# A change to a kernel

A Trainium2 kernel in raw Bass for eight cores. Each change is traced through the code before it is run; then its result is given, and at the end why.

## The inputs

From the reference program:

~~~python
kernel_name = 'mk_decoder_preln_d2_seqx_r2_6e9c13'
~~~

The reference program's inputs, by name, type and shape, before any split over the cores:

~~~text
x: float32 [8, 100, 512]
ctx_768: float32 [8, 722, 384]
L0_attn_time_decay: float32 [512]
L0_attn_time_first: float32 [512]
L0_attn_w_tk: float32 [512, 512]
L0_attn_w_tv: float32 [512, 512]
L0_attn_w_tr: float32 [512, 512]
L0_attn_w_ck: float32 [512, 2048]
L0_attn_w_cv: float32 [2048, 512]
L0_attn_w_cr: float32 [512, 512]
L0_attn_ln1_g: float32 [512]
L0_attn_ln1_b: float32 [512]
L0_attn_ln2_g: float32 [512]
L0_attn_ln2_b: float32 [512]
L0_attn_mix_k: float32 [1, 1, 512]
L0_attn_mix_v: float32 [1, 1, 512]
L0_attn_mix_r: float32 [1, 1, 512]
L0_attn_cmix_k: float32 [1, 1, 512]
L0_attn_cmix_r: float32 [1, 1, 512]
L0_xattn_Wq: float32 [512, 512]
L0_xattn_bq: float32 [512]
L0_xattn_Wk: float32 [384, 512]
L0_xattn_bk: float32 [512]
L0_xattn_Wv: float32 [384, 512]
L0_xattn_bv: float32 [512]
L0_xattn_Wo: float32 [512, 512]
L0_xattn_bo: float32 [512]
L0_ffn_centroids: float32 [8, 512]
L0_ffn_W1: float32 [8, 512, 2048]
L0_ffn_b1: float32 [8, 2048]
L0_ffn_W2: float32 [8, 2048, 512]
L0_ffn_b2: float32 [8, 512]
L1_attn_weight_q: float32 [512, 512]
L1_attn_weight_k: float32 [512, 512]
L1_attn_weight_v: float32 [512, 512]
L1_attn_theta: float32 [512]
L1_xattn_Wq: float32 [512, 1024]
L1_xattn_Wk: float32 [384, 1024]
L1_xattn_Wv: float32 [384, 1024]
L1_xattn_Wo: float32 [1024, 512]
L1_xattn_bo: float32 [512]
L1_ffn_qweights: int32 [6, 512, 512]
L1_ffn_scales: float32 [6, 512, 32]
L1_ffn_biases: float32 [6, 512]
L1_ffn_lora_a: float32 [6, 32, 512]
L1_ffn_lora_b: float32 [6, 512, 32]
L1_ffn_ln_gamma: float32 [3, 512]
L1_ffn_ln_beta: float32 [3, 512]
~~~

## The kernel

This version passes the check below. Parts that the changes do not touch are left out, as marked.

~~~python
from contextlib import ExitStack
import concourse.bass as bass
from concourse import mybir
from concourse.alu_op_type import AluOpType as ALU
F32, F32R, I32 = mybir.dt.float32, mybir.dt.float32r, mybir.dt.int32
ACT = mybir.ActivationFunctionType
AX = mybir.AxisListType
CORES = 8
P = 128
B, S, C = 8, 100, 512
KC = C // P
NKV, CKV = 722, 384
# ... lines 13 to 20 left out
NJ = FF // C
# ... lines 22 to 35 left out
def mlp_order(experts):
    n, lag = experts * NJ, 2 if experts == 1 else 3
    order = [(0, s) for s in range(lag)]
    for s in range(n):
        if s + lag < n:
            order.append((0, s + lag))
        order.append((1, s))
    return order
def stream():
    blocks = [("w", n) for n in ("w_tk", "w_tv", "w_tr")] + [("kv", "Wk"), ("kv", "Wv")]
# ... lines 46 to 49 left out
    blocks += [("kv", "xWk0"), ("w", "rq"), ("w", "rk"), ("w", "rv")]
    blocks += [("kv", "xWk1"), ("kv", "xWv0"), ("kv", "xWv1")]
# ... lines 52 to 56 left out
AT = {b: i for i, b in enumerate(STREAM)}
def places():
    at = [b % RING for b in range(len(STREAM))]
    after = [b - RING for b in range(len(STREAM))]
    mlp = [AT["w", ("L0", second, s)] for second, s in mlp_order(1)]
    cr, wq, wo = (AT["w", n] for n in ("w_cr", "Wq", "Wo"))
    owners = [AT["w", "w_tk"], AT["w", "w_tv"], AT["w", "w_tr"], AT["kv", "Wk"], mlp[0], mlp[1], cr, mlp[2], mlp[3], mlp[4],
              mlp[5], mlp[6], AT["kv", "Wv"], mlp[7], wq, wo]
    for b, owner in enumerate(owners, RING):
        after[b] = owner
# ... lines 67 to 80 left out
        self.eng, self.sem, self.n = eng, sem, 0
# ... lines 82 to 86 left out
class Core:
    def __init__(self, nc, ctx, d):
        self.nc, self.d, self.ctx = nc, d, ctx
        self.sems = {}
        self.ps = ctx.enter_context(nc.psum_tensor("ps", [P, 8, 512], F32))
# ... lines 92 to 103 left out
        self.xt = sb("xt", [P, KC, S])
# ... lines 105 to 128 left out
    def sem(self, name):
        if name not in self.sems:
            self.sems[name] = self.ctx.enter_context(self.nc.semaphore(name))
        return self.sems[name]
# ... lines 133 to 138 left out
    def load_block(self, sp, b):
# ... lines 140 to 142 left out
        sem, d = self.load[PLACE[b]], self.d
        if kind == "w":
            sp.dma_start(self.slot(b), d["w"][d["w_at"][what]].rearrange("p (k n) -> p k n", n=C)).then_inc(sem, 16)
        elif kind == "kv":
            sp.dma_start(self.slot(b)[:, 0:KX], d["kv"][d["kv_at"][what]].rearrange("p (k n) -> p k n", n=C)).then_inc(sem, 16)
# ... lines 148 to 168 left out
def keep_warm(m, pe, bank, n):
    for _ in range(n):
        pe.matmul(m.ps[:, bank, 0:P], m.ident[:, :], m.ident[:, :], start=True, stop=True)
def to_channels(m, pe, src, bank, chunks=KC):
    for k in range(chunks):
        last = pe.transpose(m.ps[:, bank, k * S:(k + 1) * S], src[:, k * P:(k + 1) * P], m.ident[0:S, 0:S])
    return last
def turned(m, bank, chunks=KC):
    return m.ps[:, bank, 0:chunks * S].rearrange("p (k s) -> p k s", s=S)
def linear_channels(m, pe, b, src, bank):
    m.wait_block(pe, b)
    for c in range(KC):
        for k in range(KC):
            last = pe.matmul(m.ps[:, bank, c * S:(c + 1) * S], m.slot(b)[:, k, c * P:(c + 1) * P], src[:, k, :],
                             start=k == 0, stop=k == KC - 1)
    return last
def linear_tokens(m, pe, b, src, bank, start=True, stop=True):
    m.wait_block(pe, b)
    for k in range(KC):
        last = pe.matmul(m.ps[0:S, bank, :], src[:, k, :], m.slot(b)[:, k, :], start=start and k == 0, stop=stop and k == KC - 1)
# ... lines 189 to 196 left out
class TimeMix:
# ... lines 198 to 205 left out
    def tensor(self, pe, beside):
        m = self.m
        pe.wait_ge(m.sem("const_load"), 16)
        keep_warm(m, pe, 7, 8)
        pe.wait_ge(m.sem("tm_norm"), 1)
        to_channels(m, pe, m.xn, 3).then_inc(m.sem("tm_turn"), 1)
        keep_warm(m, pe, 7, 12)
        for i, b in enumerate(self.blocks):
            if i == 2:
                beside()
            pe.wait_ge(m.sem("tm_mixed"), KC * (i + 1))
            linear_channels(m, pe, b, self.a[:, i], i).then_inc(m.sem("tm_mm"), 1)
# ... lines 218 to 223 left out
    def scalar(self, act, beside):
        m = self.m
        beside(0)
        act.wait_ge(m.sem("tm_k"), 1)
        for c in range(KC):
            act.activation(self.a[:, 0, c], self.k[:, c], ACT.Identity, bias=m.col("time_first", c)
                           ).then_inc(m.sem("tm_first"), 1)
        act.wait_ge(m.sem("wkv_diff"), 1)
        act.activation(self.t[:, :, :, :], self.t[:, :, :, :], ACT.Exp).then_inc(m.sem("wkv_exp"), 1)
        act.wait_ge(m.sem("tm_mm"), 2)
        act.activation(self.v[:, :, :], turned(m, 1), ACT.Copy).then_inc(m.sem("tm_v"), 1)
        beside(1)
        act.wait_ge(m.sem("wkv_diff"), 2)
        act.activation(self.qq[:, :, :], self.qq[:, :, :], ACT.Ln).then_inc(m.sem("wkv_exp"), 1)
        beside(2)
        act.wait_ge(m.sem("wkv_diff"), 3)
        act.activation(self.t[:, :, :, :], self.t[:, :, :, :], ACT.Exp).then_inc(m.sem("wkv_exp"), 1)
        act.wait_ge(m.sem("tm_mm"), 3)
        act.activation(self.r[:, :, :], turned(m, 2), ACT.Exp, scale=-1.0).then_inc(m.sem("tm_v"), 1)
        beside(3)
        act.wait_ge(m.sem("wkv_diff"), 4)
        act.activation(self.f[:, :, :, :], self.f[:, :, :, :], ACT.Exp).then_inc(m.sem("wkv_exp"), 1)
        beside(4)
    def vector(self, dve, own):
# ... lines 248 to 265 left out
        dve.tensor_copy(k_[:, :, :], turned(m, 0)).then_inc(m.sem("tm_k"), 1)
# ... lines 267 to 320 left out
class WideMLP:
    A_BANK, T_BANK, Y_BANK = 0, 2, 4
    def __init__(self, m, name, experts, pairs, bufs, relu, plain=None):
# ... lines 324 to 327 left out
        self.lag = 2 if relu else 3
# ... lines 329 to 334 left out
    def sem(self, n):
        return self.m.sem(f"{self.name}_{n}")
# ... lines 337 to 346 left out
    def high(self, act, i, part=slice(0, KC)):
# ... lines 348 to 352 left out
        ins = act.activation(self.pair(i)[:, 0, part], m.slot(self.raw[i])[:, part], ACT.Copy)
# ... lines 354 to 360 left out
    def product(self, pe, bank, src, i, start, stop):
        if i < self.whole:
            return linear_tokens(self.m, pe, self.raw[i], self.plain, bank, start, stop)
# ... lines 364 to 367 left out
        if i == 0:
            return self.first_product(pe, bank, src, w)
        for k in range(KC):
            for a, b in ((0, 0), (1, 0), (0, 1)):
                last = pe.matmul(self.m.ps[0:S, bank, :], src[:, a, k, :], w[:, b, k, :], start=start and k == 0 and a == b,
                                 stop=stop and k == KC - 1 and b == 1)
        return last
    def first_product(self, pe, bank, src, w):
        pe.wait_ge(self.sem("x_high"), 1)
        for a, b in ((0, 0), (0, 1), (1, 0)):
# ... lines 378 to 381 left out
            for k in range(KC):
                last = pe.matmul(self.m.ps[0:S, bank, :], src[:, a, k, :], w[:, b, k, :], start=k == 0 and a == b,
                                 stop=k == KC - 1 and a == 1)
        return last
    def tensor(self, pe, beside):
        m, n = self.m, self.n
        for s in range(-2, n + self.lag - 2):
            if s + 2 < n:
                t = s + 2
                if t >= 2:
                    pe.wait_ge(self.sem("evac"), t - 1)
                self.product(pe, self.A_BANK + t % 2, m.xp, self.index[0, t], True, True).then_inc(self.sem("a_mm"), 1)
            if 0 <= s + 1 < n:
                t = s + 1
                pe.wait_ge(self.sem("evac"), t + 1)
                if t >= 2:
                    pe.wait_ge(self.sem("hb"), t - 1)
                to_channels(m, pe, self.hs[:, t % 2], self.T_BANK + t % 2).then_inc(self.sem("turn"), 1)
            beside(s)
            b = s - self.lag + 2
            if b >= 0:
                e, j = divmod(b, NJ)
                pe.wait_ge(self.sem("h_low"), b + 1)
                if j == 0 and e >= 2:
                    pe.wait_ge(self.sem("y"), e - 1)
                self.product(pe, self.Y_BANK + e % 2, self.hp[:, b % 2], self.index[1, b], j == 0, j == NJ - 1
                             ).then_inc(self.sem("b_mm"), 1)
    def evac(self, act, t):
# ... lines 410 to 413 left out
        act.activation(self.hs[:, t % 2], m.ps[0:S, self.A_BANK + t % 2, :], ACT.Relu if self.relu else ACT.Copy
                       ).then_inc(self.sem("evac"), 1)
    def activate(self, act, t):
# ... lines 417 to 419 left out
        if self.relu:
            act.wait_ge(self.sem("turn"), t + 1)
            act.activation(self.hb[:, t % 2], turned(m, self.T_BANK + t % 2), ACT.Square).then_inc(self.sem("hb"), 1)
# ... lines 423 to 427 left out
    def round(self, act, t):
# ... lines 429 to 431 left out
        if t in self.fast:
            ins = act.activation(self.hp[:, t % 2, 0], self.hidden(t), ACT.Copy)
# ... lines 434 to 442 left out
    def scalar(self, act):
        n = self.n
        blocks = len(self.order)
        done = PAIRS
        for s in range(-2, n):
            if s >= -1 and s not in (0, 1) and done < blocks:
                self.high(act, done)
                done += 1
            if s >= 0 and s not in self.fast:
                self.round(act, s)
            if s + 2 < n:
                self.evac(act, s + 2)
            if s >= -1 and done < blocks:
                self.high(act, done)
                done += 1
            if 0 <= s + 1 < n:
                self.activate(act, s + 1)
    def vector(self, dve, finish, beside):
# ... lines 461 to 463 left out
        def bias(t):
# ... lines 465 to 467 left out
            dve.tensor_tensor(self.hb[:, t % 2], turned(m, self.T_BANK + t % 2), spread(m.col("b1", t * KC, KC)),
# ... lines 469 to 495 left out
def split_tokens_scalar(m, act, src, ready, name):
    act.wait_ge(*ready)
    act.activation(m.xp[:, 0], src, ACT.Copy).then_inc(m.sem(f"{name}_x_high"), 1)
# ... lines 499 to 502 left out
    def scalar(self, act, gate):
        self.high(act, 2)
        self.high(act, 3)
        self.evac(act, 0)
        self.high(act, 4)
        self.evac(act, 1)
        self.activate(act, 0)
        gate()
        self.evac(act, 2)
        self.high(act, 5)
        self.activate(act, 1)
        self.high(act, 6)
        self.evac(act, 3)
        self.activate(act, 2)
        self.high(act, 7)
        self.activate(act, 3)
# ... lines 519 to 540 left out
    def tensor(self, pe, ahead):
        m = self.m
        pe.wait_ge(m.sem("cm_norm"), 1)
        to_channels(m, pe, m.xn, 3).then_inc(m.sem("cm_turn"), 1)
        ahead(pe)
        def gate(s):
            if s != -1:
                return
            pe.wait_ge(m.sem("cm_mixed"), 2 * KC)
            linear_tokens(m, pe, self.cr, self.a[:, 2], self.GATE_BANK).then_inc(m.sem("cm_cr"), 1)
        pe.wait_ge(m.sem("cm_mixed"), KC)
        self.mlp.tensor(pe, gate)
    def scalar(self, act, ahead):
        m = self.m
        split_tokens_scalar(m, act, self.a[:, 1], (m.sem("cm_mixed"), KC), "L0")
        ahead()
        def gate():
            act.wait_ge(m.sem("cm_cr"), 1)
            act.wait_ge(m.sem("L0_x_low"), 1)
            act.activation(self.gate, m.ps[0:S, self.GATE_BANK, :], ACT.Exp, scale=-1.0).then_inc(m.sem("cm_exp"), 1)
        self.mlp.scalar(act, gate)
# ... lines 562 to 564 left out
        own(dve.tensor_tensor(m.x[:, :], m.x[:, :], m.u[:, :], ALU.add))
        dve.wait_ge(m.sem("cm_turn"), 1)
        for k in range(KC):
            own(dve.tensor_scalar(self.h[:, k, 1:], m.ps[:, 3, k * S:(k + 1) * S], m.col("ln2_g", k), m.col("ln2_b", k),
                                  ALU.mult, ALU.add))
        mix_tokens(m, dve, own, self.h, self.b[:, 0], [(self.a[:, 1 + i], n) for i, n in enumerate(("cmix_k", "cmix_r"))],
                   "cm_mixed")
        split_tokens_vector(m, dve, self.a[:, 1], "L0")
        def gate():
            dve.wait_ge(m.sem("cm_exp"), 1)
            own(dve.tensor_scalar(self.gate, self.gate, 1.0, None, ALU.add))
            own.settle()
            own(dve.reciprocal(self.gate, self.gate))
            own.settle()
        def finish(e):
            dve.wait_ge(m.sem("L0_b_mm"), NJ)
            own(dve.tensor_tensor(self.t[:, :], m.ps[0:S, WideMLP.Y_BANK, :], self.gate, ALU.mult))
            own.settle()
            own(dve.tensor_tensor(m.x[:, :], m.x[:, :], self.t[:, :], ALU.add))
            own.settle()
        self.mlp.vector(dve, finish, gate)
class KeysValues:
    def __init__(self, m, name, D, wk, wv, kt, vv, bias, banks, high=None):
        self.banks, self.highs = banks, high
        self.m, self.name, self.D, self.kt, self.vv, self.bias = m, name, D, kt, vv, bias
        self.w = wk + wv
        KG = 2 * KC
        self.groups = [("k", i, i, g) for i in range(len(wk)) for g in range(KG)]
        self.keys = len(self.groups)
        self.groups += [("v", i, len(wk) + i, r) for i in range(len(wv)) for r in range(KVC)]
        self.done = [max(g + 1 for g, group in enumerate(self.groups) if group[2] == b) for b in range(len(self.w))]
# ... lines 596 to 602 stand in the diff
        m = self.m
        m.wait_block(act, self.w[b])
        if b >= 2:
            act.wait_ge(m.sem(f"{self.name}_kv_mm"), self.done[b - 2])
        act.activation(self.highs[:, b % 2], m.slot(self.w[b])[:, 0:KX], ACT.Copy).then_inc(m.sem(f"{self.name}_w_high"), 1)
    def low(self, dve, b):
        m = self.m
        dve.wait_ge(m.sem(f"{self.name}_w_high"), b + 1)
        dve.tensor_tensor(m.ring_low[:, PLACE[self.w[b]], 0:KX], m.slot(self.w[b])[:, 0:KX], self.highs[:, b % 2].bitcast(F32),
                          ALU.subtract).then_inc(m.sem(f"{self.name}_w_low"), 1)
    def tensor(self, pe, lo, hi, chunks=(0, KX)):
        m = self.m
        if self.highs:
            pe.wait_ge(m.sem("ctx_low"), 2 * KX)
        else:
            pe.wait_ge(m.sem("ctx_load0"), 16)
# ... lines 619 to 627 stand in the diff
                passes = ((0, 0), (1, 0), (0, 1))
            else:
                m.wait_block(pe, self.w[b])
                if g >= KC:
                    pe.wait_ge(m.sem("ctx_load1"), 16)
                w, ctx = (m.slot(self.w[b]),), (m.ctx_t,)
                passes = ((0, 0),)
            for k in range(*chunks):
                for pw, pc in passes:
                    first, final = k == 0 and (pw, pc) == passes[0], k == KX - 1 and (pw, pc) == passes[-1]
                    if what == "k":
                        n, c = divmod(j, KC)
                        part = KPARTS[n]
                        last = pe.matmul(m.ps[:, bank, 0:part.stop - part.start], w[pw][:, k, c * P:(c + 1) * P], ctx[pc][:, k, part],
                                         start=first, stop=final)
                    else:
                        last = pe.matmul(m.ps[0:self.rows(j), bank, :], ctx[pc][:, k, j * P:j * P + self.rows(j)], w[pw][:, k, :],
                                         start=first, stop=final)
            if chunks[1] == KX:
                last.then_inc(m.sem(f"{self.name}_kv_mm"), 1)
    def scalar(self, act, lo, hi):
        m = self.m
# ... lines 650 to 656 stand in the diff
                to, of = self.kt[:, i * KC + c, part], m.ps[:, bank, 0:part.stop - part.start]
                if self.bias:
                    ins = act.activation(to, of, ACT.Identity, bias=m.col("bk", c))
                else:
                    ins = act.activation(to, of, ACT.Copy)
            else:
                if g == self.keys:
                    act.wait_ge(m.sem(f"{self.name}_pad"), 1)
                hs, n = C // self.D, self.rows(j)
                ins = act.activation(self.vv[0:n, j, i * hs:(i + 1) * hs, :],
                                     m.ps[0:n, bank, :].rearrange("p (h d) -> p h d", d=self.D), ACT.Copy)
            ins.then_inc(m.sem(f"{self.name}_kv"), 1)
    def vector_pad(self, dve):
        dve.memset(self.vv[:, KVC - 1], 0.0).then_inc(self.m.sem(f"{self.name}_pad"), 1)
class Attention:
    S_BANK, T_BANK, O_BANK, OUT_BANK = 0, 4, 7, 3
    N = H // 2
    TURNS = (slice(0, 5), slice(5, 10), slice(10, 2 * KVC))
    def __init__(self, m, name, D, kv, clip, bufs):
        self.m, self.name, self.D, self.kv, self.clip = m, name, D, kv, clip
        self.pr, self.pt, self.ot, self.qh = bufs
        self.slots = self.pr.shape[1]
        self.width = KPARTS[0].stop if clip else KH
        self.chunks = H * D // P
        self.early = 12 if clip else 14
    def sem(self, n):
        return self.m.sem(f"{self.name}_{n}")
    def head(self, p, j):
        return 4 * (p // 2) + p % 2 + 2 * j if self.clip else 2 * p + j
    def scores(self, j):
        b = self.S_BANK + 2 * j
# ... lines 688 to 699 left out
    def copied(self, p, b):
        if self.clip:
            return self.sem("pt_act"), 3 * p + b + 1
        return (self.sem("pt_dve"), p + 1) if b == 1 else (self.sem("pt_act"), 2 * p + b // 2 + 1)
    def ready(self):
        return self.sem("clip" if self.clip else "exp")
    def value_bank(self, p):
        last = p >= self.N - 2 if self.clip else p == self.N - 1
        return self.S_BANK if last else self.O_BANK
# ... lines 709 to 712 left out
    def tensor(self, pe, fill, project):
        m, D = self.m, self.D
        pe.wait_ge(m.sem("probs_pad"), 1)
        def score(p):
            c = p // 2 if self.clip else p
            pe.wait_ge(self.sem("q"), p + 1 if self.clip else p // KC + 1)
            if p >= 1:
                pe.wait_ge(self.sem("scores"), 2 * p)
            for n, part in enumerate((slice(0, self.width), slice(self.width, NKV))):
                for j in range(2):
                    rows = slice(j * P // 2, (j + 1) * P // 2)
                    last = pe.matmul(self.scores(j)[:, n, 0:part.stop - part.start], self.qh[rows, p, :], self.kv.kt[rows, c, part],
# ... lines 725 to 739 left out
        def out(p):
            for b in range(len(self.TURNS)):
                pe.wait_ge(*self.copied(p, b))
            if p == KC and not self.clip:
                pe.wait_ge(self.sem("half"), 1)
            at, c = (p % 2 * D, p // 2) if self.clip else (0, p % KC)
            for k in range(KVC):
                for j in range(2):
                    r = at + j * P // 2
                    last = pe.matmul(m.ps[r:r + D, self.value_bank(p), c * S:(c + 1) * S], self.kv.vv[:, k, self.head(p, j), :],
                                     self.pt[:, j * KVC + k, :], start=k == 0, stop=k == KVC - 1)
            last.then_inc(self.sem("o_mm"), 1)
        def values():
            pe.wait_ge(self.sem("kv"), len(self.kv.groups))
            pe.wait_ge(self.sem("pad"), 1)
        def spread_sums(n, lo, hi):
            pe.wait_ge(self.sem("rec"), n)
            if n == 1:
                pe.wait_ge(self.sem("scores"), H)
            else:
                pe.wait_ge(self.sem("spread"), -(-(self.chunks - 1) // KC))
            heads = P // D
            for c in range(lo, hi):
                for j in range(heads):
                    h = c * heads + j
                    last = pe.matmul(self.spread_at(c)[j * D:(j + 1) * D], m.rec[:, h:h + 1].to_broadcast([S, D]), m.ident[0:S, 0:S],
                                     start=True, stop=True)
            last.then_inc(self.sem("spread_mm"), 1)
        pe.wait_ge(self.sem("kv"), self.kv.keys)
        lag, N, most = (2 if self.clip else 1), self.N, self.chunks - 1
        if self.clip:
            fill(0)
        for i in range(N + lag - 1):
            if 1 <= i <= lag:
# ... lines 774 to 785 stand in the diff
        project(0, most - 1)
        spread_sums(2, most, most + 1)
        out(N - 1)
        project(most - 1, most + 1)
    def turned_bank(self, eng, p, b):
        part = self.TURNS[b]
        eng.wait_ge(self.sem("turn"), len(self.TURNS) * p + b + 1)
        return (self.pt[:, part, :].rearrange("p k s -> p (k s)"), self.m.ps[:, self.T_BANK + b, 0:(part.stop - part.start) * S])
    def scalar(self, act, extra=None):
        m = self.m
        def evac(p, b):
            to, of = self.turned_bank(act, p, b)
            act.activation(to, of, ACT.Copy).then_inc(self.sem("pt_act"), 1)
        def bounds(p):
            act.wait_ge(self.sem("scores"), 2 * p + 2)
            part = slice(self.slot(p, 0), self.slot(p, 0) + 2)
            act.activation(m.bound[:, part, 0], m.nmax[:, part, 0], ACT.Exp, bias=m.low_clamp[:, :]).then_inc(self.sem("bound"), 1)
        def exp(p, j):
            row = self.probs(p, j)
            if self.clip:
                act.activation(row, row, ACT.Exp, bias=self.nmax(p, j), scale=-1.0).then_inc(self.sem("exp"), 1)
            else:
                act.wait_ge(self.sem("scores"), 2 * p + j + 1)
                act.activation(row, row, ACT.Exp, bias=self.nmax(p, j), scale=-1.0, accum_out=self.sums(p, j)
                               ).then_inc(self.sem("exp"), 1)
        def spread_copy(n, lo, hi):
            act.wait_ge(self.sem("spread_mm"), n)
            act.activation(self.qh[:, lo:hi], self.spread_of(lo, hi), ACT.Copy).then_inc(self.sem("spread"), 1)
        lag, most = 2 if self.clip else 1, self.chunks - 1
        for i in range(self.N + lag):
            if i == self.N + lag - 1:
                for lo in range(0, most, KC):
                    spread_copy(1, lo, min(lo + KC, most))
            if self.clip:
                if i >= lag:
                    for b in range(3):
                        evac(i - lag, b)
# ... lines 823 to 826 left out
            else:
                if i < self.N:
                    exp(i, 0)
                if i >= lag:
                    evac(i - lag, 0)
                if i < self.N:
                    exp(i, 1)
                if i >= lag:
                    evac(i - lag, 2)
# ... lines 836 to 838 left out
    def vector(self, dve, own, extra=None):
        m = self.m
        def fetch(p, j):
# ... lines 842 to 844 left out
            least, op = (-CLAMP, ALU.max) if self.clip else (1.0, ALU.mult)
# ... lines 846 to 848 left out
        def clip(p, j):
            dve.wait_ge(self.sem("exp"), 2 * p + j + 1)
            row = self.probs(p, j)
            dve.tensor_scalar(row, row, m.bound[:, self.slot(p, j)], None, ALU.max, ALU.add, accum_out=self.sums(p, j)
                              ).then_inc(self.sem("clip"), 1)
# ... lines 854 to 859 left out
        def scale(n, pairs, lo, hi):
# ... lines 861 to 863 left out
            if hi <= KC and not self.clip:
                dve.wait_ge(self.sem("half"), 1)
                of = to
            else:
                of = turned(m, self.value_bank(pairs - 1))[:, lo % KC:lo % KC + hi - lo]
            ins = dve.tensor_tensor(to, of, self.qh[:, lo:hi], ALU.mult)
            if self.clip:
# ... lines 871 to 875 left out
        for i in range(N):
# ... lines 877 to 880 left out
            if self.clip:
                if i >= 1:
                    clip(i - 1, 0)
                    clip(i - 1, 1)
            else:
                if i == KC + 1:
                    dve.wait_ge(self.sem("o_mm"), KC)
                    dve.tensor_copy(self.ot[:, 0:KC], turned(m, self.O_BANK)).then_inc(self.sem("half"), 1)
# ... lines 889 to 892 left out
        if self.clip:
            clip(N - 1, 0)
            clip(N - 1, 1)
# ... lines 896 to 905 left out
class CrossAttention:
    def __init__(self, m, name, D, wq, wo, kv, biases, bufs):
        self.m, self.name, self.D, self.wq, self.wo, self.biases = m, name, D, wq, wo, biases
        self.core = Attention(m, name, D, kv, biases, bufs)
# ... lines 910 to 917 left out
    def sem(self, n):
        return self.m.sem(f"{self.name}_{n}")
    def tensor(self, pe, fill, beside_turn):
        m = self.m
        pe.wait_ge(self.sem("norm"), 1)
        to_channels(m, pe, m.xn, 3).then_inc(self.sem("x_turn"), 1)
        beside_turn()
        pe.wait_ge(self.sem("xt"), 1)
        for i, b in enumerate(self.wq):
            pe.wait_ge(self.sem("kv"), self.core.kv.last_use(self.q_banks[i]))
            linear_channels(m, pe, b, m.xt, self.q_banks[i]).then_inc(self.sem("q_mm"), 1)
        def project(lo, hi):
            for c in range(lo, hi):
                i, k = divmod(c, KC)
                b = self.wo[i]
                m.wait_block(pe, b)
                pe.wait_ge(self.sem("ot"), self.turns(c))
                last = pe.matmul(m.ps[0:S, Attention.OUT_BANK, :], self.ot[:, c, :], m.slot(b)[:, k, :], start=c == 0,
                                 stop=c == self.parts * KC - 1)
                if k == KC - 1:
                    last.then_inc(self.sem("out_mm"), 1)
        self.core.tensor(pe, fill, project)
    def scalar(self, act, fill, extra):
        m = self.m
        act.wait_ge(self.sem("x_turn"), 1)
        act.activation(m.xt[:, :, :], turned(m, 3), ACT.Copy).then_inc(self.sem("xt"), 1)
        fill()
        self.core.scalar(act, extra)
    def vector(self, dve, own, extra=None, beside_query=None, beside_out=None):
# ... lines 947 to 956 left out
        for i in range(self.parts):
            dve.wait_ge(self.sem("q_mm"), i + 1)
            q = turned(m, self.q_banks[i])
# ... lines 960 to 973 left out
class Experts:
# ... lines 975 to 980 left out
        self.before = sb("before", [S, E, E])
# ... lines 982 to 989 left out
        sp.dma_start(self.before[:, :, :], m.d["before"]).then_inc(m.sem("gate_load"), 16)
    def tensor(self, pe):
        m = self.m
        pe.wait_ge(m.sem("moe_norm"), 1)
        to_channels(m, pe, m.xn, 3).then_inc(m.sem("moe_x_turn"), 1)
        keep_warm(m, pe, 7, 5)
        def gate_scores(pe):
            pe.wait_ge(m.sem("moe_xt"), 1)
            pe.wait_ge(m.sem("gate_load"), 48)
            for k in range(KC):
                last = pe.matmul(m.ps[0:S, 7, 0:E], m.xt[:, k, :], self.cen[:, k, :], start=k == 0, stop=k == KC - 1)
            last.then_inc(m.sem("gate_mm"), 1)
        self.mlp.beside_first = gate_scores
        def biases(s):
            if s == 2:
                pe.wait_ge(m.sem("gates"), 1)
                pe.transpose(m.ps[0:E, 7, 0:S], self.rank[:, :], m.ident[0:S, 0:S]).then_inc(m.sem("gate_mm"), 1)
            elif s == self.mlp.n:
                pe.wait_ge(m.sem("gate_t"), 1)
                pe.matmul(m.ps[0:S, self.B2_BANK, :], self.gt[:, :], self.b2, start=True, stop=True).then_inc(m.sem("gate_mm"), 1)
        self.mlp.tensor(pe, biases)
    def scalar(self, act):
        m = self.m
        split_tokens_scalar(m, act, turned(m, 3), (m.sem("moe_x_turn"), 1), "moe")
        act.activation(m.xt[:, :, :], turned(m, 3), ACT.Copy).then_inc(m.sem("moe_xt"), 1)
        act.wait_ge(m.sem("gate_mm"), 1)
        act.activation(self.sc[:, :], m.ps[0:S, 7, 0:E], ACT.Exp, scale=-1.0).then_inc(m.sem("gate_exp"), 1)
        act.wait_ge(m.sem("a_exp"), H)
        act.activation(m.nmax[:, 0], m.low_clamp[:, :], ACT.Gelu)
        self.mlp.scalar(act)
# ... lines 1020 to 1027 left out
    def vector(self, dve, own, at_end):
# ... lines 1029 to 1031 left out
        split_tokens_vector(m, dve, m.xt[:, :, :], "moe")
# ... lines 1033 to 1070 left out
class Retention:
    def __init__(self, m, sb, q, k):
        self.m, self.q, self.k = m, q, k
        self.theta = sb("theta", [P, KC])
        self.decay = sb("decay", [S, S])
        self.st = sb("ret_s", [S, S])
        self.blocks = [AT["w", n] for n in ("rq", "rk", "rv")]
        for i, b in enumerate(self.blocks):
            m.free[b] = (m.sem("ret_mm"), i + 1)
    def sync(self, sp):
        sp.dma_start(self.decay[:, :], self.m.d["decay"]).then_inc(self.m.sem("decay_load"), 16)
    def tensor(self, pe, between):
        m = self.m
        between(pe, 0)
        pe.wait_ge(m.sem("ret_norm"), 1)
        to_channels(m, pe, m.xn, 3).then_inc(m.sem("ret_turn"), 1)
        between(pe, 1)
        pe.wait_ge(m.sem("ret_xt"), 1)
        for i, b in enumerate(self.blocks[0:2]):
            linear_channels(m, pe, b, m.xt, i).then_inc(m.sem("ret_mm"), 1)
        linear_tokens(m, pe, self.blocks[2], m.xt, 2).then_inc(m.sem("ret_mm"), 1)
        between(pe, 2)
        pe.wait_ge(m.sem("ret_qk"), 2)
        for k in range(KC):
            last = pe.matmul(m.ps[0:S, 3, 0:S], self.k[:, k, :], self.q[:, k, :], start=k == 0, stop=k == KC - 1)
        last.then_inc(m.sem("ret_s_mm"), 1)
        between(pe, 3)
        pe.wait_ge(m.sem("ret_s"), 1)
        pe.wait_ge(m.sem("ret_v"), 1)
        pe.matmul(m.ps[0:S, 0, :], self.st[:, :], m.o[:, 0:C], start=True, stop=True).then_inc(m.sem("ret_o_mm"), 1)
        between(pe, 4)
    def scalar(self, act, between):
# ... lines 1103 to 1116 stand in the diff
            dve.wait_ge(m.sem("ret_mm"), i + 1)
            dve.tensor_tensor(to[:, :, :], turned(m, i), spread(self.theta[:, :]), ALU.mult).then_inc(m.sem("ret_qk"), 1)
        dve.wait_ge(m.sem("decay_load"), 16)
        dve.wait_ge(m.sem("ret_s_mm"), 1)
        dve.tensor_tensor(self.st[:, :], m.ps[0:S, 3, 0:S], self.decay[:, :], ALU.mult).then_inc(m.sem("ret_s"), 1)
        dve.wait_ge(m.sem("ret_o_mm"), 1)
        own(dve.tensor_tensor(m.x[:, :], m.ps[0:S, 0, :], m.x[:, :], ALU.add))
        own.settle()
class Quantised:
    HALF = 7.5
    Y_BANK, T_BANK, D_BANK = 0, 3, 4
    OWN = 3
    LOW = 32
    ROWS = LOW + LAYERS
    def __init__(self, m, sb, la, la_t, lb, bias, bias_full):
        self.m, self.la, self.la_t, self.lb = m, la, la_t, lb
        self.bias, self.bias_full = bias[0:self.ROWS, 0], bias_full
        self.both = sb("own_rows_of_bias", [self.ROWS, LAYERS])
        self.own_layer = sb("own_layer", [self.ROWS, LAYERS, S], F32R)
        self.q = [AT["q", i] for i in range(LAYERS)]
        self.s = [AT["scale", i] for i in range(LAYERS)]
        for i in range(LAYERS):
            m.free[self.q[i]] = (m.sem("f_mm"), i + 1)
            m.free[self.s[i]] = self.weighted(i)
    def sync(self, sp):
        m = self.m
        sp.wait_ge(m.sem("a_out_mm"), 1)
        sp.wait_ge(m.sem("moe_b_mm"), E * NJ)
        sp.dma_start(self.la[:, :, :, :], m.d["lora_a"]).then_inc(m.sem("lora_load"), 16)
        for j in range(KC):
# ... lines 1147 to 1159 left out
    def bias_high(self, act, keys_values):
# ... lines 1161 to 1163 left out
        act.activation(self.bias, self.bias_full[:, :], ACT.Copy).then_inc(m.sem("f_bias"), 1)
# ... lines 1165 to 1215 left out
    def bank(self, i):
        return self.m.ps[0:S, self.Y_BANK + i % 3, :]
    def tensor(self, pe):
        m = self.m
        def biases(i):
            pe.matmul(self.bank(i), self.own_layer[:, i, :], self.bias, start=True, stop=False)
        self.delta(pe, 0)
        pe.wait_ge(m.sem("f_own"), 2)
        pe.wait_ge(m.sem("f_bias"), 2)
        biases(0)
        keep_warm(m, pe, self.Y_BANK + 1, 7)
        for i in range(LAYERS):
            even = i % 2 == 0
            if even:
                pe.wait_ge(m.sem("f_h"), i // 2 + 1)
                to_channels(m, pe, m.xn if i == 0 else m.u, self.T_BANK).then_inc(m.sem("f_turn"), 1)
                pe.wait_ge(m.sem("f_xt"), i // 2 + 1)
            else:
                pe.wait_ge(m.sem("f_norm"), i // 2 + 1)
                to_channels(m, pe, m.xn, self.T_BANK).then_inc(m.sem("f_turn"), 1)
            for k in range(KC):
                if not even:
                    pe.wait_ge(m.sem("f_gelu"), KC * (i // 2) + k + 1)
                pe.wait_ge(m.sem("f_sum"), KC * i + k + 1)
                last = pe.matmul(self.bank(i), m.xt[:, k, :], m.slot(self.q[i])[:, k, :], start=False, stop=k == KC - 1)
            last.then_inc(m.sem("f_mm"), 1)
            if i + 1 < LAYERS:
                self.delta(pe, i + 1)
            if even:
                for b in range(i + 1, min(i + 3, LAYERS)):
                    biases(b)
                keep_warm(m, pe, self.T_BANK, 4)
    def scalar(self, act):
        m = self.m
        for i in range(LAYERS):
            act.wait_ge(m.sem("f_turn"), i + 1)
            if i % 2 == 0:
                act.activation(m.xt[:, :, :], turned(m, self.T_BANK), ACT.Copy).then_inc(m.sem("f_xt"), 1)
            else:
                for k in range(KC):
                    g = (i // 2) * KC + k
                    act.activation(m.xt[:, k, :], m.ps[:, self.T_BANK, k * S:(k + 1) * S], ACT.Gelu, scale=m.col("gamma", g),
                                   bias=m.col("beta", g)).then_inc(m.sem("f_gelu"), 1)
    def vector(self, dve, own):
# ... lines 1260 to 1265 left out
        for i in range(LAYERS):
            bank = self.bank(i)
            dve.wait_ge(m.sem("f_mm"), i + 1)
            if i % 2 == 0:
                norm(m, dve, own, bank, m.xn[:, :], EPS * self.HALF ** 2).then_inc(m.sem("f_norm"), 1)
# ... lines 1271 to 1276 left out
            elif i < LAYERS - 1:
                dve.scalar_tensor_tensor(m.u[:, :], bank, 1 / self.HALF, m.u[:, :], ALU.mult, ALU.add).then_inc(m.sem("f_h"), 1)
                self.add(dve, i + 1)
                dve.wait_ge(m.sem("f_h"), i // 2 + 2)
            else:
                dve.scalar_tensor_tensor(m.x[:, :], bank, 1 / self.HALF, m.x[:, :], ALU.mult, ALU.add).then_inc(m.sem("f_out"), 1)
def build(nc, d):
    with ExitStack() as ctx:
# ... lines 1285 to 1306 left out
        kv0 = KeysValues(m, "a", 32, [AT["kv", "Wk"]], [AT["kv", "Wv"]], kt0, vv0, True, (6, 5, 7))
# ... lines 1308 to 1311 left out
        kv1 = KeysValues(m, "b", 64, [AT["kv", f"xWk{i}"] for i in range(2)], [AT["kv", f"xWv{i}"] for i in range(2)], kt1, vv1, False, (6, 7, 4, 5), kv_high)
        x1 = CrossAttention(m, "b", 64, [AT["w", f"xWq{i}"] for i in range(2)], [AT["w", f"xWo{i}"] for i in range(2)], kv1, False,
                            (pr1, pt1, ot1, qh1))
        ffn = Quantised(m, sb, la, la_t, lb, bias, moe.rows)
        N0, N1 = len(kv0.groups), len(kv1.groups)
        CUTS = (0, 3, 4, 6, 8, N1 - 4)
        def heads_load(sp, i):
            sp.dma_start(m.bo_row[:, :], d["bo"][i:i + 1].to_broadcast([S, C])).then_inc(m.sem(f"bo_load{i}"), 16)
        with nc.Block() as block:
            @block.sync
            def _(sp):
# ... lines 1323 to 1328 left out
                m.load_block(sp, AT["kv", "Wk"])
                m.load_block(sp, AT["w", "w_tr"])
                sp.dma_start(m.ctx_t[:, :, KPARTS[1]], d["ctx"][:, :, KPARTS[1]]).then_inc(m.sem("ctx_load1"), 16)
                for b in range(AT["kv", "Wv"], RING):
                    m.load_block(sp, b)
                after = AT["kv", "xWv1"]
# ... lines 1335 to 1340 left out
                    if b == after:
                        sp.wait_ge(m.sem("a_out_mm"), 1)
                        heads_load(sp, 1)
                        ffn.sync(sp)
                    if b == AT["scale", 1]:
                        ffn.sync_bias(sp)
                sp.wait_ge(m.sem("f_out"), 1)
                sp.dma_start(d["out"], m.x[:, :]).then_inc(m.sem("store"), 16)
                sp.wait_ge(m.sem("store"), 16)
            @block.tensor
            def _(pe):
                tm.tensor(pe, lambda: kv0.tensor(pe, 0, 2))
                kv0.tensor(pe, 2, 6)
                kv0.tensor(pe, 6, 7, (0, 2))
                tm.tensor_back(pe)
                kv0.tensor(pe, 6, 7, (2, KX))
                kv0.tensor(pe, 7, 8)
                cmix.tensor(pe, lambda pe: kv0.tensor(pe, 8, 10))
                kv0.tensor(pe, 10, N0 - 2)
                def values(i):
                    if i < 3:
                        kv0.tensor(pe, N0 - 2, N0 - 1, (i, i + 1))
                    else:
                        kv0.tensor(pe, N0 - 1, N0)
                x0.tensor(pe, lambda i: values(i + 1), lambda: values(0))
                keep_warm(m, pe, 7, 12)
                moe.tensor(pe)
                pe.wait_ge(m.sem("moe_y"), E - 1)
                ret.tensor(pe, lambda pe, i: kv1.tensor(pe, CUTS[i], CUTS[i + 1]))
                def beside_turn():
# ... lines 1371 to 1377 stand in the diff
                def beside_scans(i):
                    if i == 2:
                        kv0.scalar(act, 0, 2)
                    if i == 4:
                        kv0.scalar(act, 2, 8)
                def beside_heads(i):
                    if i < 2:
                        kv0.scalar(act, N0 - 2 + i, N0 - 1 + i)
                tm.scalar(act, beside_scans)
                cmix.scalar(act, lambda: kv0.scalar(act, 8, 10))
                kv0.scalar(act, 10, N0 - 2)
                x0.scalar(act, lambda: moe.scalar_ahead(act), beside_heads)
                moe.scalar(act)
                act.wait_ge(m.sem("moe_turn"), E * NJ)
                act.wait_ge(m.sem("moe_hg"), E * NJ)
                kv1.high(act, 0)
                act.wait_ge(m.sem("moe_h_low"), E * NJ)
                act.wait_ge(m.sem("moe_b_mm"), E * NJ - 1)
                kv1.high(act, 1)
                ret.scalar(act, lambda i: kv1.scalar(act, CUTS[i], CUTS[i + 1]))
                kv1.scalar(act, CUTS[2], kv1.done[0])
                kv1.high(act, 2)
# ... lines 1400 to 1406 stand in the diff
            def _(pool):
                own = Steps(pool, m.sem("pool_own"))
                pool.memset(m.power[:, :], -0.5).then_inc(m.sem("power"), 1)
                pool.wait_ge(m.sem("power"), 1)
                inverse_deviation(m, pool, 1)
                inverse_deviation(m, pool, 2)
                inverse_deviation(m, pool, 3)
                pool.wait_ge(m.sem("tm_back"), 1)
                pool.memset(pr0[:, :, NKV:], 0.0).then_inc(m.sem("probs_pad"), 1)
                inverse_deviation(m, pool, 4)
                moe.gpsimd_ahead(pool)
                inverse_deviation(m, pool, 5)
                def split_context(t):
                    step, odd = divmod(t - 4, 2)
                    k, quarter = divmod(step, 4)
                    if odd or not 0 <= k < KX:
                        return
                    part = KPARTS[quarter % 2]
                    if quarter < 2:
                        pool.wait_ge(m.sem("a_out_mm"), 1)
                        own(pool.tensor_copy(m.ctx_high[:, k, part], m.ctx_t[:, k, part]))
                    else:
                        own.settle()
                        pool.tensor_tensor(m.ctx_low[:, k, part], m.ctx_t[:, k, part], m.ctx_high[:, k, part].bitcast(F32),
                                           ALU.subtract).then_inc(m.sem("ctx_low"), 1)
                moe.gpsimd(pool, own, split_context)
                inverse_deviation(m, pool, 6)
                inverse_deviation(m, pool, 7)
                for i in range(ffn.OWN):
                    ffn.weight_pool(pool, own, i)
# ... lines 1437 to 1443 left out
            def _(dve):
# ... lines 1445 to 1450 left out
                moe.vector(dve, own, lambda: kv1.low(dve, 0))
                ret.vector(dve, own, lambda: (kv1.low(dve, 1), ffn.own_parts(dve, own)))
                kv1.vector_pad(dve)
                kv1.low(dve, 2)
                kv1.low(dve, 3)
                x1.vector(dve, own, None, lambda: ffn.factors(dve), lambda: ffn.bias_low(dve))
# ... lines 1457 to 1462 left out
def kernel(**inputs):
# ... lines 1464 to 1491 left out
    for kind in ("w", "kv"):
# ... lines 1493 to 1523 left out
~~~

## The check

Each version is built for the chip and then run in the instruction-level simulator with its race detector on. The run must end, and the outputs must be finite and agree with the reference within bounds. A version can fail by a data race, a semaphore race, a deadlock, NaN or inf, wrong values, a read of memory that it has not written, or a refusal by the build. The simulator fills memory that was never written with NaN and refuses most reads of bytes that still belong to an earlier tile.

## Change 1, to the kernel above

~~~diff
--- before.py
+++ after.py
@@ -596,7 +596,11 @@
         for b, block in enumerate(self.w):
             m.free[block] = (m.sem(f"{name}_kv_mm"), self.done[b])
     def last_use(self, bank):
-        return max([g + 1 for g in range(len(self.groups)) if self.banks[g % len(self.banks)] == bank], default=1)
+        return max([g + 1 for g in range(len(self.groups)) if self.bank(g) == bank], default=1)
+    def bank(self, g):
+        if self.highs and g == len(self.groups) - 1:
+            return Attention.O_BANK
+        return self.banks[g % len(self.banks)]
     def rows(self, r):
         return P if r < KVC - 1 else KVR
     def high(self, act, b):
@@ -619,9 +623,9 @@
         for g in range(lo, hi):
             what, i, b, j = self.groups[g]
             n = len(self.banks)
+            bank = self.bank(g)
             if g >= n and chunks[0] == 0:
-                pe.wait_ge(m.sem(f"{self.name}_kv"), g - n + 1)
-            bank = self.banks[g % n]
+                pe.wait_ge(m.sem(f"{self.name}_kv"), max(e + 1 for e in range(g) if self.bank(e) == bank))
             if self.highs:
                 pe.wait_ge(m.sem(f"{self.name}_w_low"), b + 1)
                 w, ctx = (self.highs[:, b % 2], m.ring_low[:, PLACE[self.w[b]]]), (m.ctx_high, m.ctx_low)
@@ -650,7 +654,7 @@
         for g in range(lo, hi):
             what, i, _, j = self.groups[g]
             act.wait_ge(m.sem(f"{self.name}_kv_mm"), g + 1)
-            bank = self.banks[g % len(self.banks)]
+            bank = self.bank(g)
             if what == "k":
                 n, c = divmod(j, KC)
                 part = KPARTS[n]
@@ -774,12 +778,17 @@
                 fill(i)
             if i < N:
                 score(i)
-            if i == lag:
+            if i == lag and self.clip:
                 values()
             if i >= lag + 1:
                 out(i - lag - 1)
+            if i == lag and not self.clip:
+                pe.wait_ge(self.sem("kv"), len(self.kv.groups) - 1)
             if i >= lag:
                 turn(i - lag)
+            if i == lag and not self.clip:
+                fill(i + 1)
+                values()
         spread_sums(1, 0, most)
         out(N - 2)
         turn(N - 1)
@@ -1103,14 +1112,14 @@
         m = self.m
         act.activation(self.theta[:, :], m.col("theta", 0, KC), ACT.Exp, scale=0.0).then_inc(m.sem("ret_theta"), 1)
         between(0)
-        act.wait_ge(m.sem("ret_turn"), 1)
-        act.activation(m.xt[:, :, :], turned(m, 3), ACT.Copy).then_inc(m.sem("ret_xt"), 1)
         between(1)
         act.wait_ge(m.sem("ret_mm"), 3)
         act.activation(m.o[:, 0:C], m.ps[0:S, 2, :], ACT.Copy).then_inc(m.sem("ret_v"), 1)
     def vector(self, dve, own, after_norm):
         m = self.m
         norm(m, dve, own, m.x[:, :], m.xn[:, :]).then_inc(m.sem("ret_norm"), 1)
+        dve.wait_ge(m.sem("ret_turn"), 1)
+        dve.tensor_copy(m.xt[:, :, :], turned(m, 3)).then_inc(m.sem("ret_xt"), 1)
         after_norm()
         dve.wait_ge(m.sem("ret_theta"), 1)
         for i, to in enumerate((self.q, self.k)):
@@ -1371,7 +1380,7 @@
                     ffn.turn_factors(pe)
                     kv1.tensor(pe, N1 - 4, N1 - 2)
                     pe.wait_ge(m.sem("f_factor"), 2)
-                x1.tensor(pe, lambda i: kv1.tensor(pe, N1 - 2, N1), beside_turn)
+                x1.tensor(pe, lambda i: kv1.tensor(pe, N1 - 3 + i, N1 - 2 + i), beside_turn)
                 ffn.tensor(pe)
             @block.scalar
             def _(act):
@@ -1400,7 +1409,7 @@
                 kv1.scalar(act, kv1.done[0], kv1.done[1])
                 kv1.high(act, 3)
                 kv1.scalar(act, kv1.done[1], N1 - 4)
-                x1.scalar(act, lambda: kv1.scalar(act, N1 - 4, N1 - 2), lambda i: kv1.scalar(act, N1 - 2, N1) if i == 0 else None)
+                x1.scalar(act, lambda: kv1.scalar(act, N1 - 4, N1 - 2), lambda i: kv1.scalar(act, N1 - 2 + i, N1 - 1 + i) if i < 2 else None)
                 ffn.bias_high(act, (m.sem("b_kv_mm"), N1))
                 ffn.scalar(act)
             @block.gpsimd
~~~

### Trace

1. Hunks in order.
 - `last_use` and new `bank(g)`: the bank of the last kv1 group; the wait values given to query banks.
 - `KeysValues.tensor`: bank choice and the wait before a bank is reused, semaphore `a_kv`/`b_kv`.
 - `KeysValues.scalar`: the same bank choice for the evacuation.
 - `Attention.tensor`: for `not self.clip`, `values()` moves behind `turn(0)`, a wait for `kv` at 27 stands before it, and `fill(2)` is added.
 - `Retention`: the copy of PSUM bank 3 to `m.xt` moves from ScalarE to VectorE; semaphores `ret_turn`, `ret_xt`.
 - `x1.tensor`: the fill lambda becomes one group per call.
 - `x1.scalar`: the extra lambda becomes one group per call.

2. Group numbers. `NKV` 722 over 128 gives KVC 6, last rows 82; `CKV` 384 gives KX 3. kv1 has 2·8 = 16 key groups and 2·6 = 12 value groups, so N1 = 28, `done` = [8, 16, 22, 28]. Banks (6, 7, 4, 5): group 24 is in 6, 25 in 7, 26 in 4, and 27 was in 5 and is now in 7. kv0 has 8 + 6 = 14 groups on (6, 5, 7), with `highs` None, so `bank` is the old formula.

3. Reuse waits. For kv0, `max(e + 1 for e in range(g) if ...)` gives g − 3 + 1, the old number. For kv1, g = 4 gives 1, g = 16 gives 13, g = 26 gives 23, and g = 27 looks for bank 7: e = 25, so 26. The max is never empty because it is evaluated only for g ≥ n. ScalarE picks the same bank through `self.bank(g)`. Python evaluates the name `Attention` at call time, after the class exists. Closed.

4. Does every group still get issued and evacuated exactly once? PE: `CUTS` covers 0 to 24, `beside_turn` 24 and 25, `fill(1)` is `kv1.tensor(26, 27)`, `fill(2)` is `kv1.tensor(27, 28)`. The older `if 1 <= i <= lag` calls fill only at i = 1 with lag 1, so there is no third call. ScalarE: up to 24, then 24–25 in its fill, then extra(0) = 26 and extra(1) = 27, nothing for i ≥ 2. The call site of `extra` is left out; `beside_heads` already relies on calls for i = 0 and 1. Counts agree at 28.

5. Does the new order make a cycle? PE: score(0); group 26; score(1), needing `scores` ≥ 2 from VectorE; wait kv 27; turn(0); group 27, needing kv 26; wait kv 28; then score(2), out(0).
 ScalarE at i = 0 runs exp(0,0) and exp(0,1), which need scores of p = 0. Extra(0) needs kv_mm 27, and `fill(1)` precedes PE's kv wait. At i = 1, exp(1,·) needs score(1), already issued; evac(0,·) needs turn(0), issued; extra(1) needs kv_mm 28, issued before `values()`. If extra ran ahead of the exps in a trip, extra(1) would still depend only on turn(0), whose exps belong to trip 0. No cycle in the printed part.

6. Banks at turn(0). It writes 4, 5 and 6. Their last kv groups are 26, 23 and 24, all below the awaited 27, and ScalarE increments on evacuation. Group 27 writes bank 7 after kv 26, so group 25 has been read out. out(0) writes bank 7 at i = 2, after `values()` saw 28, so group 27 has been read out. Running group 27 beside ScalarE and VectorE evacuations of 4, 5 and 6 touches different banks, and the Trainium skill's PSUM page states collisions per bank and quadrant. Closed.

7. Could the query wait reach the last group? `pe.wait_ge(self.sem("kv"), self.core.kv.last_use(self.q_banks[i]))` runs before any fill. `last_use(7)` was 26 and is now 28; `last_use(5)` was 28 and is now 24. If `q_banks` of x1 holds 7, PE waits for group 27, which only its own later `fill(2)` issues: a deadlock. `q_banks` is set in lines 910 to 917, which are left out. The passing code excludes 4 and 5 from it (27 and 28 would have hung already), and since score(0) writes banks 0–3 after only the first `q`, the second query bank is likely 6 or 7. With 6 the value stays 25 and is met by ScalarE's fill. The printed lines do not settle it. `default=1` shows only that some query bank was foreseen outside `banks`.

8. Data read by values. `out(0)` reads `vv` after kv 28 and `pad`, so group 27's rows of `vv[0:82, 5]` are written first. The pad memset precedes ScalarE's value copies through the wait at g = 16. Closed.

9. SBUF overlap. Earlier, every kv matmul had finished before turn(0), so before any write to `pt1`. Now evac(0,0) can write `pt1` while group 27 reads `highs`, `ring_low`, `ctx_high` and `ctx_low`. Whether `pt1` shares bytes with one of those is in lines 1285 to 1311, left out. `pr1` could already be written by fetch(0) while groups 26 and 27 were being read. Possible, not shown.

10. Retention copy on VectorE. It reads bank 3 after `ret_turn` 1, which the last transpose raises; the Trainium skill says matmuls complete in program order. The output write to `m.xt` follows PE's older reader, the gate matmul, through the same PE order. The previous ScalarE writer is covered because PE waited `moe_xt`. PE's next readers wait `ret_xt`, now raised by VectorE. The next writer, x1's ScalarE copy, follows `x_turn`, and PE had passed `ret_xt` and the ret matmuls by then. Bank 3's next writer, `ret_s_mm`, waits `ret_qk` 2, raised later on VectorE. Closed.

11. Legality and liveness of that copy. The passing code has a VectorE copy of a turned PSUM bank into a matmul operand: `dve.tensor_copy(self.ot[:, 0:KC], turned(m, self.O_BANK))`; shapes [P, KC, S] match. VectorE waits `ret_turn` before `after_norm`, that is before `kv1.low(dve, 1)`. PE up to the turn needs groups 0–2 with `w_low` 1, from moe's vector, and `ret_norm`, raised just before. Group 3 uses block 0 as well. Group 8, first of block 1, comes in between(4). No cycle.

12. ScalarE without its `ret_turn` wait: between(0) and between(1) wait kv_mm 3 and 4, then `ret_mm` 3 guards bank 2. PE's groups 4 and 5 need kv 1 and 2, raised in between(0) as before. Closed.

13. Block release: xWv1 frees at kv_mm 28, now after turn(0). Nothing between needs a later load, since score and turn read `qh`, `kt` and probabilities. `bias_high` waits 28 after the heads. Closed.

14. Weighing. No printed line fails. The riskiest new access is group 27 in bank 7; it is closed by `values()` before out(0) and by the reuse wait at 26. What remains is a query in bank 7 (a certain hang if so) and `pt1` sharing bytes with kv operands (a race). `last_use` was rewritten together with the bank choice, which favours a query bank other than 7. The forecast is a pass, with the hang as the main alternative.

Verdict before the run: it passes the check (chance of passing: 68 in 100).

### Result

The version passed the check. It also gave the right result on a Trainium2 chip.

## Why change 1 passed

A near version failed with a data race:

~~~text
PsumBankConflict: PSUM bank conflict (core 0): Activation READ(ps) and the earlier PE WRITE(ps) both use PSUM bank 4, partitions 0-31, and nothing orders them: the earlier instruction is PE instruction #1752 and engine Activation is only synchronized with PE instructions through #1743.
Prior Instruction I-2510 :  PE Matmult out=[dt.float32@ps_set+2448:[[4096, 128], [1, 100]]] in=[dt.float32@ident_set:[[128, 100], [1, 100]], dt.float32@pr1_set+512:[[3072, 100], [1, 128]]] start_tensor_calc=True stop_tensor_calc=True is_transpose=True tile_size=(128, 128) tile_position=(0, 0)  update:S[b_turn]++1
[cut]
~~~

From that version to this one:

~~~diff
--- before.py
+++ after.py
@@ -783,4 +783,6 @@
             if i >= lag + 1:
                 out(i - lag - 1)
+            if i == lag and not self.clip:
+                pe.wait_ge(self.sem("kv"), len(self.kv.groups) - 1)
             if i >= lag:
                 turn(i - lag)
@@ -1408,5 +1410,5 @@
                 kv1.high(act, 3)
                 kv1.scalar(act, kv1.done[1], N1 - 4)
-                x1.scalar(act, lambda: kv1.scalar(act, N1 - 4, N1 - 2), lambda i: kv1.scalar(act, N1 - 2, N1) if i == 0 else None)
+                x1.scalar(act, lambda: kv1.scalar(act, N1 - 4, N1 - 2), lambda i: kv1.scalar(act, N1 - 2 + i, N1 - 1 + i) if i < 2 else None)
                 ffn.bias_high(act, (m.sem("b_kv_mm"), N1))
                 ffn.scalar(act)
~~~

The easiest place to break was `turn(0)`. It transposes into `self.T_BANK + b`, which is banks 4, 5 and 6, while the last kv1 groups still pass through those banks. `values()`, whose wait for all 28 groups used to stand before `turn(0)`, now stands after it. In its place `pe.wait_ge(self.sem("kv"), len(self.kv.groups) - 1)` waits for 27: ScalarE has then copied group 26 out of bank 4, and groups 23 and 24 out of 5 and 6. Group 27 uses bank 7, which `turn` does not touch.

The near version lacks that wait. Its message names a PE transpose from `pr1` that raises `b_turn` in bank 4, against a ScalarE read of `ps`. That read is the evacuation of group 26: `self.banks[26 % 4]` is 4, group 22 had been read out of bank 4 before group 26 was issued, and a ScalarE read of the transposes would first wait for `b_turn`.

The extra lambda changed too, though no printed line makes that necessary for a pass. The near version evacuates both `N1 - 2` and `N1 - 1` at i = 0, and group 27 is now issued only by `fill(i + 1)` after `turn(0)`. With the new wait and the old lambda, PE would wait for group 26's evacuation, which needs nothing later, and would then issue group 27, so the printed lines show no deadlock. Splitting the call lets ScalarE run `exp(1, ...)` and `evac(0, ...)` without standing at group 27 first, if the left-out call of `extra` stands at the end of a trip.

The rule on bank and quadrant conflicts comes from the message and the Trainium skill's PSUM page.

The trace in hindsight. The forecast was right. Step 6 decided it: 26, 23 and 24 are the last kv groups in banks 4, 5 and 6, all covered by a count of 27.



Step 7 left open whether a query uses bank 7; its "likely 6 or 7" was a guess over left-out lines, and the pass rules out bank 7, which would have hung at 28. Step 9's doubt about `pt1` sharing bytes is settled for the simulator's run by the absence of a reported race. Step 4 also rested on the unseen call of `extra`.

To carry over. When a wait for all evacuations is moved behind a writer of the same PSUM banks, list the last group in each bank that writer touches, and check that the wait left in front of it covers them and can be met before the later groups are issued.
